# A change to a kernel

A Trainium2 kernel in raw Bass. Each change is traced through the code before it is run; then its result is given, and at the end why.

## The inputs

From the reference program:

~~~python
kernel_name = 'mk_gnn_resnorm_d1_gnn_r32_dfb0d1'
_drawn_inputs = setup_inputs
def setup_inputs(seed: int=0):
    np.random.seed(seed)
    _w = jnp.asarray
    def _rec_inputs():
        import jax
        import jax.numpy as jnp
        _gk = jax.random.key(seed)
        x = 0.0001712 + 1 * jax.random.normal(jax.random.fold_in(_gk, 1), (3125, 16), jnp.float32)
        src = jax.random.randint(jax.random.fold_in(_gk, 2), (100000,), 0, 3125, jnp.int32)
        dst = jax.random.randint(jax.random.fold_in(_gk, 3), (100000,), 0, 3125, jnp.int32)
        _o = jnp.argsort(dst, stable=True)
        src = src[_o]
        dst = dst[_o]
        edge_attr_6 = jax.random.uniform(jax.random.fold_in(_gk, 11), (100000, 6), jnp.float32, 0.0, 1)
        return (x, src, dst, edge_attr_6)
    x, src, dst, edge_attr_6 = _rec_inputs()
    def _L0_gnn_setup():
        import jax, jax.numpy as jnp
        import numpy as np
        LATENT = 16
        KDIM = 128
        EDIM = 6
        DEPTH = 4
        N_NODES = 50000
        N_EDGES = 25000
        def _kernel_net(edge_attr, kW1, kb1, kW2, kb2, kW3, kb3):
            h = jax.nn.gelu(edge_attr @ kW1 + kb1)
            h = jax.nn.gelu(h @ kW2 + kb2)
            return h @ kW3 + kb3
        key = jax.random.key(seed)
        ks = jax.random.split(key, 12)
        inp = {'nodes': jax.random.normal(ks[0], (N_NODES, LATENT), dtype=jnp.float32), 'edge_index': jax.random.randint(ks[1], (2, N_EDGES), 0, N_NODES, dtype=jnp.int64), 'edge_attr': jax.random.uniform(ks[2], (N_EDGES, EDIM), dtype=jnp.float32), 'kW1': jax.random.normal(ks[3], (EDIM, KDIM), dtype=jnp.float32) / np.sqrt(EDIM), 'kb1': jnp.zeros((KDIM,), dtype=jnp.float32), 'kW2': jax.random.normal(ks[4], (KDIM, KDIM), dtype=jnp.float32) / np.sqrt(KDIM), 'kb2': jnp.zeros((KDIM,), dtype=jnp.float32), 'kW3': jax.random.normal(ks[5], (KDIM, LATENT * LATENT), dtype=jnp.float32) / np.sqrt(KDIM), 'kb3': jnp.zeros((LATENT * LATENT,), dtype=jnp.float32), 'root_W': jax.random.normal(ks[6], (DEPTH, LATENT, LATENT), dtype=jnp.float32) / np.sqrt(LATENT), 'root_b': jnp.zeros((DEPTH, LATENT), dtype=jnp.float32)}
        return inp
    _L0_gnn_all = _L0_gnn_setup()
    _L0_gnn_in = {k: v for k, v in _L0_gnn_all.items() if k in ('kW1', 'kb1', 'kW2', 'kb2', 'kW3', 'kb3', 'root_W', 'root_b')}
    del _L0_gnn_all
    return {'x': x, 'src': src, 'dst': dst, 'edge_attr_6': edge_attr_6, 'L0_gnn_kW1': _L0_gnn_in['kW1'], 'L0_gnn_kb1': _L0_gnn_in['kb1'], 'L0_gnn_kW2': _L0_gnn_in['kW2'], 'L0_gnn_kb2': _L0_gnn_in['kb2'], 'L0_gnn_kW3': _L0_gnn_in['kW3'], 'L0_gnn_kb3': _L0_gnn_in['kb3'], 'L0_gnn_root_W': _L0_gnn_in['root_W'], 'L0_gnn_root_b': _L0_gnn_in['root_b']}
def setup_inputs(seed=0):
    import zlib
    import numpy as np
    out = dict(_drawn_inputs(seed))
    spreads = {'L0_gnn_kb1': (0.0, 0.443),
     'L0_gnn_kb2': (0.0, 0.1),
     'L0_gnn_kb3': (0.0, 0.1),
     'L0_gnn_root_b': (0.0, 0.1)}
    factors = {'edge_attr_6': 3.866}
    for name, (base, spread) in spreads.items():
        noise = np.random.default_rng([zlib.crc32(name.encode()), seed]).standard_normal(out[name].shape)
        drawn = base * np.exp(spread * noise) if base else spread * noise
        out[name] = jnp.asarray(drawn.astype(out[name].dtype))
    for name, factor in factors.items():
        out[name] = (out[name] * factor).astype(out[name].dtype)
    return out
~~~

## The kernel

This version passes the check below. Parts that the changes do not touch are left out, as marked.

~~~python
import concourse.bass as bass
from concourse import mybir
# ... lines 3 to 8 stand in the diff
ACT = mybir.ActivationFunctionType
AX = mybir.AxisListType
# ... lines 11 to 16 stand in the diff
    lo = -(-n_nodes // P)
# ... lines 18 to 29 stand in the diff
def at_least(eng, sem, value):
    if not isinstance(value, int) or value > 0:
        eng.wait_ge(sem, value)
def gnn_kernel(nc, x, src, dst, edge_attr, kW1, kb1, kW2, kb2, kW3, kb3, root_W, root_b, consts, out):
    N, LAT = x.shape
    E, ED = edge_attr.shape
    K = kW2.shape[0]
    DEPTH = root_W.shape[0]
    d = layout(N, E, LAT)
    LO, HI, NT, NG, RB = d["LO"], d["HI"], d["NT"], d["NG"], d["RB"]
    cols, ncols = constants(N, E, LAT)
    NW = -(-N // SL)
    FULL, REST = E // P, E % P
    NL = LO * LAT
    NLD = NL + LO
# ... lines 45 to 53 stand in the diff
        def sb(name, shape, dt=F32):
            return ctx.enter_context(nc.sbuf_tensor(name, shape, dt))
        def sem(name):
            return ctx.enter_context(nc.semaphore(name))
        cst = sb("cst", [P, ncols])
        ident = cst[:, cols["ident"][0]:cols["ident"][1]]
        slot_tile = cst[:, cols["slot_tile"][0]:cols["slot_tile"][1]]
        slot = cst[:, cols["slot"][0]:cols["slot"][1]]
        slots = cst[:, cols["slots"][0]:cols["slots"][1]]
# ... lines 63 to 73 stand in the diff
        rb = sb("rb", [P, DEPTH, LAT])
        rows_i = sb("rows_i", [P, 2, RB, P], I32)
        rows_f = sb("rows_f", [P, 2, RB, P])
# ... lines 77 to 80 left out
        wide_any = sb("wide_any", [P, 1])
        narrow = sb("narrow", [P, 1])
# ... lines 83 to 88 stand in the diff
        rel = sb("rel", [P, NT])
        picked = sb("picked", [P, NG, TG])
# ... lines 91 to 95 left out
        attrT = sb("attrT", [P, 4 * P])
        h1 = [sb(f"h1_{b}", [K, 4 * P]) for b in range(2)]
        h2T = [sb(f"h2T_{b}", [K, 4 * P]) for b in range(2)]
# ... lines 99 to 108 stand in the diff
        hot_lo = sb("hot_lo", [P, LO], BF16)
        spread = [sb(f"spread{b}", [P, 3, NLD], BF16) for b in range(2)]
# ... lines 111 to 121 left out
        bank = [ctx.enter_context(nc.psum_tensor(f"bank{i}", [P, 512], F32)) for i in range(8)]
        ps_g = bank[0:2]
# ... lines 124 to 135 stand in the diff
        attr_loaded = first_sem
        attr_turned = sem("attr_turned")
        attrT_ready = sem("attrT_ready")
        mm1_done = sem("mm1_done")
        h1_ready = sem("h1_ready")
        mm2_done = sem("mm2_done")
        h2T_ready = sem("h2T_ready")
        h2_turned = sem("h2_turned")
        h2_ready = sem("h2_ready")
        h2_stored = [sem("h2_stored0"), sem("h2_stored1")]
        h2_loaded = [sem("h2_loaded0"), sem("h2_loaded1")]
        ix_ready = sem("ix_ready")
        gathers_begun = sem("gathers_begun")
# ... lines 149 to 154 stand in the diff
        xsum_copied = sem("xsum_copied")
        slot_done = sem("slot_done")
        hot_ready = sem("hot_ready")
        split_step = sem("split_step")
        slot_read = sem("slot_read")
# ... lines 160 to 168 stand in the diff
                @block.gpsimd
                def _(pool):
                    pool.dma_reset()
                    for s in every:
                        pool.sem_clear(s)
        def setup():
            block = ctx2.enter_context(nc.Block())
            @block.sync
            def _(sp):
# ... lines 178 to 184 stand in the diff
                    sp.dma_start(w1[32 * j:32 * j + ED, :], kW1).then_inc(s_load, 16)
                x_rows = x.rearrange("(h l) f -> h (l f)", l=LO)
                sp.dma_start(x0[0:HI, :, :].rearrange("p l f -> p (l f)"), x_rows).then_inc(s_load, 16)
                sp.dma_start(xn[0:HI, :, :].rearrange("p l f -> p (l f)"), x_rows).then_inc(s_load, 16)
# ... lines 189 to 195 left out
                for w, a in enumerate((src, dst)):
                    whole = FULL // P
                    if whole:
                        sp.dma_start(rows_i[:, w, 0:whole, :],
                                     a[0:whole * P * P].rearrange("(g r e) -> r g e", r=P, e=P)).then_inc(s_rows, 16)
                    more = FULL - whole * P
                    if more:
                        sp.dma_start(rows_i[0:more, w, whole, :],
                                     a[whole * P * P:FULL * P].rearrange("(r e) -> r e", e=P)).then_inc(s_rows, 16)
# ... lines 205 to 211 stand in the diff
                pool.memset(root[:, :, :], 0.0).then_inc(s_fill, 1)
                pool.memset(rows_i[:, 0, :, :], 0).then_inc(s_fill, 1)
                pool.memset(rows_i[:, 1, :, :], int(NOWHERE)).then_inc(s_fill, 1)
                pool.memset(ones[:, :], 1.0).then_inc(s_fill, 1)
# ... lines 216 to 221 stand in the diff
                def link(ins):
# ... lines 223 to 231 stand in the diff
                link(nc.vector.tensor_reduce(most[:, :], real[:, :, :], AX.X, ALU.max))
                link(nc.vector.tensor_tensor(wide[:, :], most[:, :], least[:, :], ALU.subtract))
# ... lines 234 to 237 left out
                for r in range(RB):
                    n = min(P, NT - r * P)
                    at = slice(r * P, r * P + n)
# ... lines 241 to 255 stand in the diff
                    nc.tensor.matmul(bank[r % 2][:, 0:P], ones[:, :], diag[:, r, :], start=True, stop=True)
                    nc.tensor.transpose(bank[r % 2][:, P:2 * P], rows_f[:, 0, r, :], ident)
                    nc.tensor.transpose(bank[r % 2][:, 2 * P:3 * P], rows_f[:, 1, r, :], ident).then_inc(s_mm, 1)
                nc.tensor.matmul(bank[2][:, 0:1], ones[:, :], wide_any[:, :], start=True, stop=True).then_inc(s_mm, 1)
        def windows(new_base):
            with nc.Block() as block:
                @block.vector
                def _(dve):
                    done = [0]
                    def link(ins):
                        done[0] += 1
                        ins.then_inc(s_chain, 1)
                        dve.wait_ge(s_chain, done[0])
# ... lines 269 to 279 left out
                    link(nc.vector.tensor_reduce(node_hi[:, :], below[:, :, :], AX.X, ALU.add))
                    link(nc.vector.tensor_scalar(node_hi[:, :], node_hi[:, :], -1.0, None, ALU.add))
# ... lines 282 to 288 stand in the diff
                step(0, 0, 0)
                step(1, 1, 0)
# ... lines 291 to 297 stand in the diff
                    sp.wait_ge(h2_ready, 4 * (g + 1))
                    sp.dma_start(h2_dram[bass.ds(g * P, P), :], h2[b][:, :, :].rearrange("p t k -> p (t k)"))\
                      .then_inc(h2_stored[b], 16)
                def step(g, b, half):
                    if not with_mlp:
# ... lines 303 to 311 stand in the diff
                                         .rearrange("(t e) f -> e t f", e=P)).then_inc(attr_loaded[b], 16)
                        if REST:
                            sp.dma_start(attr[b][0:REST, t, 0:ED], edge_attr[FULL * P:E, :]).then_inc(attr_loaded[b], 16)
# ... lines 315 to 320 left out
                if with_mlp:
                    store(NG - 1, 0)
                    sp.wait_ge(h2_stored[0], 16 * (NG - NG // 2))
                    sp.wait_ge(h2_stored[1], 16 * (NG // 2))
            last_loads = 16 * (bool(FULL - (NG - 1) * TG) + bool(REST))
# ... lines 326 to 361 stand in the diff
                        nc.scalar.copy(g_sb[b][:, 4 * j:4 * j + 4, :, :].rearrange("k t s i -> k (t s i)"),
                                       ps_g[j % 2][:, :]).then_inc(g_copied, 1)
# ... lines 364 to 369 stand in the diff
                steps = 5
                def spread_slots(g, b):
# ... lines 372 to 390 left out
                    for s in range(3):
                        nc.vector.tensor_tensor(
                            spread[b][:, s, 0:NL].rearrange("p (l o) -> p l o", o=LAT),
                            hot_lo[:, :].unsqueeze(2).to_broadcast([P, LO, LAT]),
                            part[s][:, 0:LAT].unsqueeze(1).to_broadcast([P, LO, LAT]), ALU.mult)
# ... lines 396 to 425 stand in the diff
                            xs[b][:, t, :, :],
# ... lines 427 to 432 stand in the diff
                nc.vector.tensor_tensor(agg[0:HI, :], agg[0:HI, :], ps_agg[0:HI, 0:NLD], ALU.add)
# ... lines 434 to 440 stand in the diff
                    at_least(pe, attrT_ready, g)
                    at_least(pe, xsum_copied, g)
                    for q in range(4):
                        last = nc.tensor.transpose(ps_attr[:, P * q:P * (q + 1)],
                                                   attr[b][:, 4 * q:4 * q + 4, :].rearrange("p t f -> p (t f)"), ident)
                    last.then_inc(attr_turned, 1)
                    pe.wait_ge(attrT_ready, g + 1)
                    for n in range(6):
# ... lines 449 to 459 left out
                        if n >= 2:
# ... lines 461 to 463 left out
                            for q in range(4):
                                last = nc.tensor.transpose(ps_t[:, P * q:P * (q + 1)],
                                                           h2T[m % 2][:, P * q:P * (q + 1)], ident)
                            last.then_inc(h2_turned, 1)
                def scatter(g, b):
                    pe.wait_ge(spread_ready, g + 1)
                    known = isinstance(g, int)
                    for s in range(3):
                        n = NLD if s == 0 else NL
                        last = nc.tensor.matmul(ps_agg[0:HI, 0:n], hot_hi[b][:, :], spread[b][:, s, 0:n],
# ... lines 474 to 484 stand in the diff
                        at_least(pe, g_copied, g * 4 + (j - 1))
                        for t in range(4):
                            last = nc.tensor.matmul(ps_g[j % 2][:, P * t:P * (t + 1)], h2[b][:, 4 * j + t, :],
                                                    xs[b][:, 4 * j + t, :, :].rearrange("p s i -> p (s i)"),
# ... lines 489 to 502 stand in the diff
                        nc.tensor.matmul(ps_slot, g_sb[b][:, :, :, i].rearrange("k t s -> k (t s)"), w3[:, LAT * i:LAT * (i + 1)],
# ... lines 504 to 513 stand in the diff
                def _(dve):
                    done = [0]
                    def link(ins):
                        done[0] += 1
                        ins.then_inc(s_chain, 1)
                        dve.wait_ge(s_chain, done[0])
# ... lines 520 to 532 left out
                    dve.wait_ge(s_mm, 2 * NCB)
                    link(nc.vector.tensor_tensor(pre[0:HI, :, :], pre[0:HI, :, :],
                                                 bank[2][0:HI, 0:NL].rearrange("p (l o) -> p l o", o=LAT), ALU.add))
# ... lines 536 to 541 stand in the diff
                    for c in range(NCB):
                        n = min(CB, NL - c * CB)
                        if c >= 2:
                            pe.wait_ge(s_copied, c)
                        nc.tensor.transpose(bank[c % 2][0:n, 0:HI], xn_f[0:HI, c * CB:c * CB + n],
                                            ident[0:HI, 0:HI]).then_inc(s_mm, 1)
                    for c in range(NCB):
                        n = min(CB, NL - c * CB)
                        pe.wait_ge(s_copied, c + 2)
                        nc.tensor.matmul(bank[2][0:HI, c * CB:c * CB + n], xT[0:n, c, :], root_l[0:n, 0:n],
                                         start=True, stop=True).then_inc(s_mm, 1)
                @block.scalar
                def _(act):
                    act.wait_ge(s_chain, 6)
                    nc.scalar.activation(xn[0:HI, :, :], pre[0:HI, :, :], ACT.Gelu_apprx_tanh).then_inc(s_load, 1)
                @block.sync
                def _(sp):
                    sp.wait_ge(s_load, 1)
# ... lines 560 to 565 stand in the diff
                @block.vector
                def _(dve):
                    done = [0]
                    def link(ins):
                        done[0] += 1
                        ins.then_inc(s_chain, 1)
                        dve.wait_ge(s_chain, done[0])
                    y, m, v = pre[0:HI, :, :], mean[0:HI, :], var[0:HI, :]
                    wide3 = [HI, LO, LAT]
                    link(nc.vector.tensor_tensor(y, x0[0:HI, :, :], xn[0:HI, :, :], ALU.add))
                    link(nc.vector.tensor_reduce(m, y, AX.X, ALU.add))
                    link(nc.vector.tensor_scalar(m, m, 1.0 / LAT, None, ALU.mult))
                    link(nc.vector.tensor_tensor(y, y, m.unsqueeze(2).to_broadcast(wide3), ALU.subtract))
                    link(nc.vector.tensor_tensor(sq[0:HI, :, :], y, y, ALU.mult))
                    link(nc.vector.tensor_reduce(v, sq[0:HI, :, :], AX.X, ALU.add))
                    link(nc.vector.tensor_scalar(v, v, 1.0 / LAT, EPS, ALU.mult, ALU.add))
                    dve.wait_ge(s_mm, 1)
                    link(nc.vector.reciprocal(v, mean[0:HI, :]))
                    link(nc.vector.tensor_tensor(y, y, v.unsqueeze(2).to_broadcast(wide3), ALU.mult))
                @block.scalar
                def _(act):
                    act.wait_ge(s_chain, 7)
                    nc.scalar.activation(mean[0:HI, :], var[0:HI, :], ACT.Sqrt).then_inc(s_mm, 1)
                @block.sync
                def _(sp):
                    sp.wait_ge(s_chain, 9)
                    sp.dma_start(out.rearrange("(h l) f -> h (l f)", l=LO),
                                 pre[0:HI, :, :].rearrange("p l f -> p (l f)")).then_inc(s_rows, 16)
                    sp.wait_ge(s_rows, 16)
        ctx2 = ExitStack()
        with ctx2:
# ... lines 597 to 608 stand in the diff
        update(0)
# ... lines 610 to 616 left out
def constant_table(n_nodes, n_edges, lat):
    import numpy as np
    d = layout(n_nodes, n_edges, lat)
    cols, n = constants(n_nodes, n_edges, lat)
    p = np.arange(P)
    table = np.zeros((P, n), np.float32)
    for name, v in (("ident", np.eye(P)),
                    ("slot_tile", p[:, None] // SL == np.arange(TG)[None]),
                    ("slot", (p % SL)[:, None]),
# ... lines 626 to 632 stand in the diff
    import numpy as np
# ... lines 634 to 647 left out
~~~

## The check

Each version is built for the chip and then run in the instruction-level simulator with its race detector on. The run must end, and the outputs must be finite and agree with the reference within bounds. A version can fail by a data race, a semaphore race, a deadlock, NaN or inf, wrong values, a read of memory that it has not written, or a refusal by the build. The simulator fills memory that was never written with NaN and refuses most reads of bytes that still belong to an earlier tile. The race detector takes semaphore waits and drains, with what follows from them, as order. Queue order serves between TensorE's matmuls and transposes, except in the row-tile case below; on another engine it does not order a compute instruction's write after an earlier compute instruction's read, whatever the distance. It also counts as data races, when nothing orders them, two engines on one PSUM bank and 32-partition quadrant, reads included; two matmuls from different row tiles of one tiling mode into one bank and quadrant; and two Pool instructions in which different Q7 cores both read or both write the same 16 partitions, the cores being counted from each operand's start partition. A wait on an engine's compute instruction covers its earlier compute instructions. Most reads of SBUF or PSUM bytes last written under another tensor's name are refused, padding included.

## Change 1, to the kernel above

~~~diff
--- before.py
+++ after.py
@@ -3,6 +3,7 @@
 from contextlib import ExitStack
 F32 = mybir.dt.float32
 BF16 = mybir.dt.bfloat16
+F16 = mybir.dt.float16
 I32 = mybir.dt.int32
 U32 = mybir.dt.uint32
 ALU = mybir.AluOpType
@@ -11,6 +12,10 @@
 P = 128
 TG = 16
 SL = 8
+PART = 9
+NPICK = 6
+BANK_PICKS = 3
+MAGIC = 1.5 * 2 ** 23
 NOWHERE = 1.0e6
 EPS = 1e-5
 def layout(n_nodes, n_edges, lat):
@@ -18,12 +23,14 @@
     hi = n_nodes // lo
     assert hi * lo == n_nodes and (lat + 1) * lo <= 512
     tiles = -(-n_edges // (P * TG)) * TG
-    return dict(LO=lo, HI=hi, NT=tiles, NG=tiles // TG, RB=-(-tiles // P))
+    return dict(LO=lo, HI=hi, NT=tiles, NG=tiles // TG, RB=-(-tiles // P),
+                NC=-(-n_nodes // (PART * P)))
 def constants(n_nodes, n_edges, lat):
     d = layout(n_nodes, n_edges, lat)
     at, cols = 0, {}
     for name, n in (("ident", P), ("slot_tile", TG), ("slot", 1), ("slots", SL),
-                    ("first_of_hi", d["HI"]), ("his", d["HI"]), ("los", d["LO"])):
+                    ("first_of_hi", d["HI"]), ("his", d["HI"]), ("los", d["LO"]),
+                    ("parts", PART), ("chunk_hi", d["NC"])):
         cols[name] = (at, at + n)
         at += n
     return cols, at
@@ -45,9 +52,12 @@
     PER = TG * LAT
     CB = 8 * LAT
     NCB = -(-NL // CB)
-    PAIRS = (NG - 3) // 2
-    assert NG % 2 == 1 and NG >= 5 and K == P and TG * SL == P
+    NC = d["NC"]
+    PL = PART * LAT
+    PAIRS = (NG - 5) // 2
+    assert NG % 2 == 1 and NG >= 7 and K == P and TG * SL == P
     nodes_dram = nc.dram_tensor("nodes_scratch", (N, LAT), F32).ap()
+    part_dram = nc.dram_tensor("src_part_scratch", (NT, P), F16).ap()
     h2_dram = nc.dram_tensor("h2_scratch", (NG * P, TG * K), F32).ap()
     ctx = ExitStack()
     with ctx:
@@ -63,11 +73,14 @@
         first_of_hi = cst[:, cols["first_of_hi"][0]:cols["first_of_hi"][1]]
         his = cst[:, cols["his"][0]:cols["his"][1]]
         los = cst[:, cols["los"][0]:cols["los"][1]]
+        parts = cst[:, cols["parts"][0]:cols["parts"][1]]
+        chunk_hi = cst[:, cols["chunk_hi"][0]:cols["chunk_hi"][1]]
         ones = sb("ones", [P, P])
+        one_b = sb("one_b", [P, 1], BF16)
         w1 = sb("w1", [P, K])
         w2 = sb("w2", [K, K])
         w3 = sb("w3", [K, LAT * LAT])
-        b3 = sb("b3", [LAT, LAT])
+        b3 = sb("b3", [3 * LAT, LAT])
         b1 = sb("b1", [K, 1])
         b2 = sb("b2", [K, 1])
         root = sb("root", [P, DEPTH, P])
@@ -83,6 +96,11 @@
         flag = sb("flag", [P, 1], I32)
         diag = sb("diag", [P, RB, P])
         src_e = sb("src_e", [P, NT], U32)
+        src_f = sb("src_f", [P, NT])
+        src_hi = sb("src_hi", [P, NT])
+        src_part = sb("src_part", [P, NT])
+        row_hi = sb("row_hi", [P, RB, P])
+        row_hi16 = sb("row_hi16", [P, RB, P], F16)
         dst_e = sb("dst_e", [P, NT])
         base0 = sb("base0", [P, NT])
         base = sb("base", [P, NT])
@@ -99,10 +117,19 @@
         h2 = [sb(f"h2_{b}", [P, TG, K]) for b in range(2)]
         ix = [sb(f"ix{b}", [P, TG], U32) for b in range(2)]
         xe = [sb(f"xe{b}", [P, TG, LAT]) for b in range(2)]
-        in_slot = [sb(f"in_slot{b}", [P, TG, SL]) for b in range(2)]
+        in_slot = [sb(f"in_slot{b}", [P, TG, SL], BF16) for b in range(2)]
+        xp = [sb(f"xp{b}", [P, TG, 3, LAT], BF16) for b in range(2)]
+        x_left = sb("x_left", [P, 2, TG, LAT])
+        hi_all = [sb(f"hi_all{b}", [P, NPICK * P], F16) for b in range(2)]
+        hot_src = [sb(f"hot_src{b}", [P, NC, NPICK * P], BF16) for b in range(2)]
+        hot_part = [sb(f"hot_part{b}", [P, NPICK, PART], BF16) for b in range(2)]
+        masked = sb("masked", [P, NPICK, PART, LAT])
+        table_f = sb("table_f", [P, NC, PL])
+        table_left = sb("table_left", [P, NC, PL])
+        table = sb("table", [P, NC, 3, PL], BF16)
         xs = [sb(f"xs{b}", [P, TG, SL, LAT]) for b in range(2)]
         g_sb = [sb(f"g_sb{b}", [K, TG, SL, LAT]) for b in range(2)]
-        xsum = sb("xsum", [LAT, P])
+        xsum = sb("xsum", [3 * LAT, P])
         part = [sb(f"part{s}", [P, LAT + 1], BF16) for s in range(3)]
         left = [sb(f"left{s}", [P, LAT]) for s in range(2)]
         hot_hi = [sb(f"hot_hi{b}", [P, HI], BF16) for b in range(2)]
@@ -124,12 +151,15 @@
         ps_agg = bank[2]
         ps_slot = bank[3][:, 0:LAT]
         ps_deg = bank[3][:, LAT:LAT + 1]
-        ps_xsum = bank[4][0:LAT, 0:P]
+        ps_xsum = bank[4][0:3 * LAT, 0:P]
         ps_attr, ps_1, ps_2, ps_t = bank[4:8]
+        ps_pick = bank[5:7]
         s_chain = sem("s_chain")
         s_load = sem("s_load")
         s_fill = sem("s_fill")
         s_rows = sem("s_rows")
+        s_hi = sem("s_hi")
+        s_hi_out = sem("s_hi_out")
         s_mm = sem("s_mm")
         s_copied = sem("s_copied")
         first_sem = [sem("attr_loaded0"), sem("attr_loaded1")]
@@ -149,6 +179,12 @@
         gathered = [sem("gathered0"), sem("gathered1")]
         in_slot_ready = sem("in_slot_ready")
         xs_ready = sem("xs_ready")
+        x_split = sem("x_split")
+        hi_loaded = [sem("hi_loaded0"), sem("hi_loaded1")]
+        hot_src_ready = sem("hot_src_ready")
+        picked_done = sem("picked_done")
+        masked_ready = sem("masked_ready")
+        selected = sem("selected")
         g_done = sem("g_done")
         g_copied = sem("g_copied")
         xsum_done = sem("xsum_done")
@@ -160,9 +196,10 @@
         spread_ready = sem("spread_ready")
         scattered = sem("scattered")
         agg_ready = sem("agg_ready")
-        every = [s_chain, s_load, s_fill, s_rows, s_mm, s_copied, *attr_loaded, attr_turned, attrT_ready,
+        every = [s_chain, s_load, s_fill, s_rows, s_hi, s_hi_out, s_mm, s_copied, *attr_loaded, attr_turned, attrT_ready,
                  mm1_done, h1_ready, mm2_done, h2T_ready, h2_turned, h2_ready, *h2_stored, *h2_loaded,
-                 ix_ready, gathers_begun, *gathered, in_slot_ready, xs_ready, g_done, g_copied, xsum_done, xsum_copied,
+                 ix_ready, gathers_begun, *gathered, in_slot_ready, xs_ready, x_split, *hi_loaded,
+                 hot_src_ready, picked_done, masked_ready, selected, g_done, g_copied, xsum_done, xsum_copied,
                  slot_done, hot_ready, split_step, slot_read, spread_ready, scattered, agg_ready]
         def clear_counts():
             with nc.Block() as block:
@@ -178,7 +215,8 @@
                 sp.dma_start(cst[:, :], consts).then_inc(s_load, 16)
                 sp.dma_start(w2[:, :], kW2).then_inc(s_load, 16)
                 sp.dma_start(w3[:, :], kW3).then_inc(s_load, 16)
-                sp.dma_start(b3[:, :], kb3.rearrange("(i o) -> i o", i=LAT)).then_inc(s_load, 16)
+                for s in range(3):
+                    sp.dma_start(b3[LAT * s:LAT * (s + 1), :], kb3.rearrange("(i o) -> i o", i=LAT)).then_inc(s_load, 16)
                 sp.dma_start(b1[:, :], kb1.rearrange("(k a) -> k a", a=1)).then_inc(s_load, 16)
                 sp.dma_start(b2[:, :], kb2.rearrange("(k a) -> k a", a=1)).then_inc(s_load, 16)
                 for j in range(4):
@@ -205,7 +243,14 @@
                     if REST:
                         sp.dma_start(rows_i[more:more + 1, w, whole, 0:REST],
                                      a[FULL * P:E].rearrange("(r e) -> r e", r=1)).then_inc(s_rows, 16)
-                sp.wait_ge(s_load, 16 * 21)
+                sp.wait_ge(s_hi, 1)
+                whole, more = NT // P, NT % P
+                sp.dma_start(part_dram[0:whole * P, :].rearrange("(g r) e -> r g e", r=P),
+                             row_hi16[:, 0:whole, :]).then_inc(s_hi_out, 16) if whole else None
+                if more:
+                    sp.dma_start(part_dram[whole * P:NT, :], row_hi16[0:more, whole, :]).then_inc(s_hi_out, 16)
+                sp.wait_ge(s_load, 16 * 23)
+                sp.wait_ge(s_hi_out, 16 * (bool(whole) + bool(more)))
             n_rows = 16 * 2 * (bool(FULL // P) + bool(FULL % P) + bool(REST))
             @block.gpsimd
             def _(pool):
@@ -216,6 +261,8 @@
                 for b in range(2):
                     pool.memset(attr[b][:, :, :], 0.0)
                 pool.memset(agg[:, :], 0.0)
+                pool.memset(table_f[:, :, :], 0.0)
+                pool.memset(one_b[:, :], 1.0)
             @block.vector
             def _(dve):
                 done = [0]
@@ -223,9 +270,15 @@
                     done[0] += 1
                     ins.then_inc(s_chain, 1)
                     dve.wait_ge(s_chain, done[0])
-                dve.wait_ge(s_load, 16 * 21)
+                dve.wait_ge(s_load, 16 * 23)
                 dve.wait_ge(s_rows, n_rows)
                 link(nc.vector.tensor_copy(rows_f[:, :, :, :], rows_i[:, :, :, :]))
+                def divide(hi, of):
+                    link(nc.vector.tensor_scalar(hi, of, 1.0 / PART, -(PART - 1) / 2 / PART, ALU.mult, ALU.add))
+                    link(nc.vector.tensor_scalar(hi, hi, MAGIC, None, ALU.add))
+                    link(nc.vector.tensor_scalar(hi, hi, -MAGIC, None, ALU.add))
+                divide(row_hi[:, :, :], rows_f[:, 0, :, :])
+                nc.vector.tensor_copy(row_hi16[:, :, :], row_hi[:, :, :]).then_inc(s_hi, 1)
                 link(nc.vector.tensor_reduce(least[:, :], rows_f[:, 1, :, :], AX.X, ALU.min))
                 link(nc.vector.scalar_tensor_tensor(real[:, :, :], rows_f[:, 1, :, :], NOWHERE / 2,
                                                     rows_f[:, 1, :, :], ALU.is_lt, ALU.mult))
@@ -241,15 +294,19 @@
                     dve.wait_ge(s_mm, r + 1)
                     nc.vector.tensor_copy(base0[:, at], bank[r % 2][:, 0:n])
                     nc.vector.tensor_copy(src_e[:, at], bank[r % 2][:, P:P + n])
+                    nc.vector.tensor_copy(src_f[:, at], bank[r % 2][:, P:P + n])
                     nc.vector.tensor_copy(dst_e[:, at], bank[r % 2][:, 2 * P:2 * P + n]).then_inc(s_copied, 1)
                 dve.wait_ge(s_mm, RB + 1)
                 link(nc.vector.tensor_copy(flag[:, :], bank[2][:, 0:1]))
                 link(nc.vector.tensor_scalar(narrow[:, :], bank[2][:, 0:1], 0.5, None, ALU.is_lt))
-                nc.vector.tensor_scalar(base0[:, :], base0[:, :], narrow[:, :], None, ALU.mult)
+                link(nc.vector.tensor_scalar(base0[:, :], base0[:, :], narrow[:, :], None, ALU.mult))
+                divide(src_hi[:, :], src_f[:, :])
+                nc.vector.scalar_tensor_tensor(src_part[:, :], src_hi[:, :], -float(PART), src_f[:, :],
+                                               ALU.mult, ALU.add)
             @block.tensor
             def _(pe):
                 pe.wait_ge(s_fill, 4)
-                pe.wait_ge(s_chain, 7 + RB)
+                pe.wait_ge(s_chain, 10 + RB)
                 for r in range(RB):
                     if r >= 2:
                         pe.wait_ge(s_copied, r - 1)
@@ -282,7 +339,10 @@
                     link(nc.vector.scalar_tensor_tensor(node_lo[:, :], node_hi[:, :], -float(LO), node[:, :],
                                                         ALU.mult, ALU.add))
             clear_counts()
-        def edge_pass(table, with_mlp):
+        def edge_pass(rows, with_mlp):
+            n_pick = 0 if with_mlp else NPICK
+            n_banks = n_pick // BANK_PICKS
+            n_dma = TG - n_pick
             block_ctx = nc.Block()
             block = block_ctx.__enter__()
             def over_groups(eng, step):
@@ -291,7 +351,10 @@
                 with eng.Fori(1, 1 + PAIRS) as h:
                     step(h * 2, 0, h)
                     step(h * 2 + 1, 1, h)
-                step(NG - 1, 0, (NG - 1) // 2)
+                for g in range(NG - 3, NG):
+                    step(g, g % 2, g // 2)
+            def last_group(g):
+                return isinstance(g, int) and g == NG - 1
             @block.sync
             def _(sp):
                 def store(g, b):
@@ -303,9 +366,13 @@
                         at_least(sp, g_done, 4 * (g - 1))
                         sp.dma_start(h2[b][:, :, :].rearrange("p t k -> p (t k)"),
                                      h2_dram[bass.ds(g * P, P), :]).then_inc(h2_loaded[b], 16)
+                        at_least(sp, hot_src_ready, g - 1)
+                        sp.dma_start(hi_all[b][:, :], part_dram[bass.ds(g * TG + n_dma, n_pick), :]
+                                     .rearrange("t e -> (t e)").unsqueeze(0).to_broadcast([P, n_pick * P]))\
+                          .then_inc(hi_loaded[b], 16)
                         return
                     at_least(sp, attr_turned, g - 1)
-                    if isinstance(g, int) and g == NG - 1:
+                    if last_group(g):
                         t = FULL - g * TG
                         if t:
                             sp.dma_start(attr[b][:, 0:t, 0:ED], edge_attr[g * TG * P:FULL * P, :]
@@ -326,36 +393,38 @@
             @block.gpsimd
             def _(pool):
                 def step(g, b, half):
-                    at_least(pool, gathered[b], half * (16 * TG))
+                    at_least(pool, gathered[b], half * (16 * n_dma))
                     nc.gpsimd.tensor_copy(ix[b][:, :], src_e[:, bass.ds(g * TG, TG)]).then_inc(ix_ready, 1)
                     pool.wait_ge(ix_ready, g + 1)
                     at_least(pool, xs_ready, g - 1)
                     at_least(pool, xsum_done, g - 1)
                     pool.sem_inc(gathers_begun, 1)
-                    for t in range(TG):
-                        pool.indirect_dma_start(out=xe[b][:, t, :], out_offset=None, in_=table,
+                    for t in range(n_dma):
+                        pool.indirect_dma_start(out=xe[b][:, t, :], out_offset=None, in_=rows,
                                                 in_offset=bass.IndirectOffsetOnAxis(ap=ix[b][:, t:t + 1], axis=0))\
                             .then_inc(gathered[b], 16)
                 over_groups(pool, step)
-                pool.wait_ge(gathered[0], (NG - NG // 2) * 16 * TG)
-                pool.wait_ge(gathered[1], (NG // 2) * 16 * TG)
+                pool.wait_ge(gathered[0], (NG - NG // 2) * 16 * n_dma)
+                pool.wait_ge(gathered[1], (NG // 2) * 16 * n_dma)
             @block.scalar
             def _(act):
+                def mlp(g):
+                    for n in range(5):
+                        if n < 4:
+                            i = g * 4 + n
+                            act.wait_ge(mm1_done, i + 1)
+                            at_least(act, mm2_done, i - 1)
+                            nc.scalar.activation(h1[n % 2][:, :], ps_1[:, :], ACT.Gelu_apprx_tanh,
+                                                 bias=b1[:, :]).then_inc(h1_ready, 1)
+                        if n > 0:
+                            i, m = g * 4 + (n - 1), n - 1
+                            act.wait_ge(mm2_done, i + 1)
+                            at_least(act, h2_turned, i - 1)
+                            nc.scalar.activation(h2T[m % 2][:, :], ps_2[:, :], ACT.Gelu_apprx_tanh,
+                                                 bias=b2[:, :]).then_inc(h2T_ready, 1)
                 def step(g, b, half):
-                    if with_mlp:
-                        for n in range(5):
-                            if n < 4:
-                                i = g * 4 + n
-                                act.wait_ge(mm1_done, i + 1)
-                                at_least(act, mm2_done, i - 1)
-                                nc.scalar.activation(h1[n % 2][:, :], ps_1[:, :], ACT.Gelu_apprx_tanh,
-                                                     bias=b1[:, :]).then_inc(h1_ready, 1)
-                            if n > 0:
-                                i, m = g * 4 + (n - 1), n - 1
-                                act.wait_ge(mm2_done, i + 1)
-                                at_least(act, h2_turned, i - 1)
-                                nc.scalar.activation(h2T[m % 2][:, :], ps_2[:, :], ACT.Gelu_apprx_tanh,
-                                                     bias=b2[:, :]).then_inc(h2T_ready, 1)
+                    if with_mlp and not last_group(g):
+                        mlp(g + 1)
                     at_least(act, slot_done, g - 1)
                     for j in range(4):
                         act.wait_ge(g_done, g * 4 + (j + 1))
@@ -364,6 +433,8 @@
                     act.wait_ge(xsum_done, g + 1)
                     at_least(act, slot_done, g)
                     nc.scalar.copy(xsum[:, :], ps_xsum).then_inc(xsum_copied, 1)
+                if with_mlp:
+                    mlp(0)
                 over_groups(act, step)
             @block.vector
             def _(dve):
@@ -396,30 +467,57 @@
                     nc.vector.tensor_tensor(spread[b][:, 0, NL:NLD], hot_lo[:, :],
                                             part[0][:, LAT:LAT + 1].to_broadcast([P, LO]), ALU.mult)\
                         .then_inc(spread_ready, 1)
-                def step(g, b, half):
-                    first = isinstance(g, int) and g == 0
-                    if with_mlp:
-                        dve.wait_ge(attr_turned, g + 1)
-                        at_least(dve, mm1_done, g * 4)
-                        nc.vector.tensor_copy(attrT[:, :], ps_attr[:, :]).then_inc(attrT_ready, 1)
-                    if not first:
-                        spread_slots(g - 1, 1 - b)
-                    if with_mlp:
-                        at_least(dve, g_done, 4 * (g - 1))
-                        at_least(dve, h2_stored[b], half * 16)
-                        for j in range(4):
-                            dve.wait_ge(h2_turned, g * 4 + (j + 1))
-                            nc.vector.tensor_copy(
-                                h2[b][:, :, :].rearrange("p (q j) k -> p j q k", j=4)[:, j, :, :],
-                                ps_t[:, :].rearrange("p (q k) -> p q k", k=K)).then_inc(h2_ready, 1)
+                def mlp_copies(g, b, half):
+                    dve.wait_ge(attr_turned, g + 1)
+                    at_least(dve, mm1_done, g * 4)
+                    nc.vector.tensor_copy(attrT[:, :], ps_attr[:, :]).then_inc(attrT_ready, 1)
+                    at_least(dve, g_done, 4 * (g - 1))
+                    at_least(dve, h2_stored[b], half * 16)
+                    for j in range(4):
+                        dve.wait_ge(h2_turned, g * 4 + (j + 1))
+                        nc.vector.tensor_copy(
+                            h2[b][:, :, :].rearrange("p (q j) k -> p j q k", j=4)[:, j, :, :],
+                            ps_t[:, :].rearrange("p (q k) -> p q k", k=K)).then_inc(h2_ready, 1)
+                def hot_sources(g, b, half):
+                    at_least(dve, picked_done, (g - 1) * n_banks)
+                    at_least(dve, selected, (g - 1) * n_banks)
+                    nc.vector.tensor_tensor(
+                        hot_part[b][:, :, :],
+                        src_part[:, bass.ds(g * TG + n_dma, n_pick)].unsqueeze(2).to_broadcast([P, n_pick, PART]),
+                        parts.unsqueeze(1).to_broadcast([P, n_pick, PART]), ALU.is_equal)
+                    dve.wait_ge(hi_loaded[b], half * 16 + 16)
+                    for c in range(NC):
+                        last = nc.vector.tensor_scalar(hot_src[b][:, c, :], hi_all[b][:, :], chunk_hi[:, c:c + 1],
+                                                       None, ALU.is_equal)
+                    last.then_inc(hot_src_ready, 1)
+                def select(g, b, half):
+                    at_least(dve, x_split, (g - 1) * 5)
+                    dve.wait_ge(hot_src_ready, g + 1)
+                    for j in range(n_banks):
+                        t = slice(BANK_PICKS * j, BANK_PICKS * (j + 1))
+                        dve.wait_ge(picked_done, g * n_banks + (j + 1))
+                        at_least(dve, selected, (g - 1) * n_banks + (j + 1))
+                        nc.vector.tensor_tensor(
+                            masked[:, t, :, :],
+                            ps_pick[j][:, 0:BANK_PICKS * PL].rearrange("p (t l f) -> p t l f", t=BANK_PICKS, l=PART),
+                            hot_part[b][:, t, :].unsqueeze(3).to_broadcast([P, BANK_PICKS, PART, LAT]), ALU.mult)\
+                            .then_inc(masked_ready, 1)
+                        dve.wait_ge(masked_ready, g * n_banks + (j + 1))
+                        nc.vector.tensor_reduce(xe[b][:, n_dma + BANK_PICKS * j:n_dma + BANK_PICKS * (j + 1), :],
+                                                masked[:, t, :, :].rearrange("p t l f -> p t f l"), AX.X, ALU.add)\
+                            .then_inc(selected, 1)
+                def slot_products(g, b, half):
                     at_least(dve, xsum_done, g - 1)
+                    at_least(dve, slot_done, g - 1)
                     at_least(dve, g_done, 4 * (g - 1))
                     nc.vector.tensor_tensor(in_slot[b][:, :, :],
                                             rel[:, bass.ds(g * TG, TG)].unsqueeze(2).to_broadcast([P, TG, SL]),
                                             slots.unsqueeze(1).to_broadcast([P, TG, SL]), ALU.is_equal)\
                         .then_inc(in_slot_ready, 1)
                     dve.wait_ge(in_slot_ready, g + 1)
-                    dve.wait_ge(gathered[b], half * (16 * TG) + 16 * TG)
+                    dve.wait_ge(gathered[b], half * (16 * n_dma) + 16 * n_dma)
+                    if n_pick:
+                        dve.wait_ge(selected, (g + 1) * n_banks)
                     for q in range(4):
                         t = slice(4 * q, 4 * q + 4)
                         last = nc.vector.tensor_tensor(
@@ -427,6 +525,32 @@
                             xe[b][:, t, :].unsqueeze(2).to_broadcast([P, 4, SL, LAT]),
                             in_slot[b][:, t, :].unsqueeze(3).to_broadcast([P, 4, SL, LAT]), ALU.mult)
                     last.then_inc(xs_ready, 1)
+                    of = xe[b][:, :, :]
+                    for s in range(3):
+                        nc.vector.tensor_copy(xp[b][:, :, s, :], of).then_inc(x_split, 1)
+                        if s < 2:
+                            dve.wait_ge(x_split, g * 5 + (2 * s + 1))
+                            nc.vector.tensor_tensor(x_left[:, s, :, :], of, xp[b][:, :, s, :], ALU.subtract)\
+                                .then_inc(x_split, 1)
+                            dve.wait_ge(x_split, g * 5 + (2 * s + 2))
+                            of = x_left[:, s, :, :]
+                def step(g, b, half):
+                    if with_mlp and not last_group(g):
+                        mlp_copies(g + 1, 1 - b, half + b)
+                    slot_products(g, b, half)
+                    if not (isinstance(g, int) and g == 0):
+                        spread_slots(g - 1, 1 - b)
+                    if n_pick:
+                        if not last_group(g):
+                            select(g + 1, 1 - b, half + b)
+                        if not isinstance(g, int) or g + 2 < NG:
+                            hot_sources(g + 2, b, half + 1)
+                if with_mlp:
+                    mlp_copies(0, 0, 0)
+                if n_pick:
+                    hot_sources(0, 0, 0)
+                    hot_sources(1, 1, 0)
+                    select(0, 0, 0)
                 over_groups(dve, step)
                 spread_slots(NG - 1, 0)
                 dve.wait_ge(scattered, NG)
@@ -434,7 +558,7 @@
             @block.tensor
             def _(pe):
                 def mlp(g, b, half):
-                    if isinstance(g, int) and g == NG - 1:
+                    if last_group(g):
                         pe.wait_ge(attr_loaded[b], half * 16 + last_loads)
                     else:
                         pe.wait_ge(attr_loaded[b], half * 16 + 16)
@@ -474,11 +598,26 @@
                                                 start=known and g == 0 and s == 0,
                                                 stop=known and g == NG - 1 and s == 2)
                     last.then_inc(scattered, 1)
+                def pick(g, b):
+                    pe.wait_ge(hot_src_ready, g + 1)
+                    for j in range(n_banks):
+                        at_least(pe, selected, (g - 1) * n_banks + (j + 1))
+                        for t in range(BANK_PICKS):
+                            e = (BANK_PICKS * j + t) * P
+                            for c in range(NC):
+                                for s in range(3):
+                                    last = nc.tensor.matmul(ps_pick[j][:, PL * t:PL * (t + 1)],
+                                                            hot_src[b][:, c, e:e + P], table[:, c, s, :],
+                                                            start=(c == 0 and s == 0), stop=(c == NC - 1 and s == 2))
+                        last.then_inc(picked_done, 1)
                 def step(g, b, half):
                     if with_mlp:
-                        mlp(g, b, half)
+                        if not last_group(g):
+                            mlp(g + 1, 1 - b, half + b)
                         pe.wait_ge(h2_ready, 4 * (g + 1))
                     else:
+                        if not last_group(g):
+                            pick(g + 1, 1 - b)
                         pe.wait_ge(h2_loaded[b], half * 16 + 16)
                     pe.wait_ge(xs_ready, g + 1)
                     for j in range(4):
@@ -489,14 +628,15 @@
                                                     start=True, stop=True)
                         last.then_inc(g_done, 1)
                     at_least(pe, xsum_copied, g)
+                    pe.wait_ge(x_split, g * 5 + 5)
+                    if with_mlp and not last_group(g):
+                        pe.wait_ge(attrT_ready, g + 2)
                     for t in range(TG):
-                        last = nc.tensor.matmul(ps_xsum[:, SL * t:SL * (t + 1)], xe[b][:, t, :], in_slot[b][:, t, :],
-                                                start=True, stop=True)
+                        last = nc.tensor.matmul(ps_xsum[:, SL * t:SL * (t + 1)], xp[b][:, t, :, :].rearrange("p s f -> p (s f)"),
+                                                in_slot[b][:, t, :], start=True, stop=True)
                     last.then_inc(xsum_done, 1)
-                    if not (isinstance(g, int) and g == 0):
-                        scatter(g - 1, 1 - b)
                     at_least(pe, split_step, g * 5)
-                    nc.tensor.matmul(ps_deg, in_slot[b][:, :, :].rearrange("p t s -> p (t s)"), ones[:, 0:1],
+                    nc.tensor.matmul(ps_deg, in_slot[b][:, :, :].rearrange("p t s -> p (t s)"), one_b[:, :],
                                      start=True, stop=True)
                     pe.wait_ge(g_copied, g * 4 + 4)
                     for i in range(LAT):
@@ -504,10 +644,37 @@
                                          start=(i == 0), stop=False)
                     pe.wait_ge(xsum_copied, g + 1)
                     nc.tensor.matmul(ps_slot, xsum[:, :], b3[:, :], start=False, stop=True).then_inc(slot_done, 1)
+                    if not (isinstance(g, int) and g == 0):
+                        scatter(g - 1, 1 - b)
+                if with_mlp:
+                    mlp(0, 0, 0)
+                else:
+                    pick(0, 0)
                 over_groups(pe, step)
                 scatter(NG - 1, 0)
             block_ctx.__exit__(None, None, None)
             clear_counts()
+        hi_rows, hi_rest = N // PART, N % PART
+        n_table = bool(hi_rows // P) + bool(hi_rows % P) + bool(hi_rest)
+        def load_table(sp, nodes):
+            whole, more = hi_rows // P, hi_rows % P
+            if whole:
+                sp.dma_start(table_f[:, 0:whole, :], nodes[0:whole * P * PART, :]
+                             .rearrange("(c p l) f -> p c (l f)", p=P, l=PART)).then_inc(s_rows, 16)
+            if more:
+                sp.dma_start(table_f[0:more, whole, :], nodes[whole * P * PART:hi_rows * PART, :]
+                             .rearrange("(p l) f -> p (l f)", l=PART)).then_inc(s_rows, 16)
+            if hi_rest:
+                sp.dma_start(table_f[more:more + 1, whole, 0:hi_rest * LAT], nodes[hi_rows * PART:N, :]
+                             .rearrange("(p l) f -> p (l f)", p=1)).then_inc(s_rows, 16)
+        def split_table(dve, link, loaded):
+            dve.wait_ge(s_rows, loaded)
+            of = table_f[:, :, :]
+            for s in range(3):
+                link(nc.vector.tensor_copy(table[:, :, s, :], of))
+                if s < 2:
+                    link(nc.vector.tensor_tensor(table_left[:, :, :], of, table[:, :, s, :], ALU.subtract))
+                    of = table_left[:, :, :]
         def update(layer):
             with nc.Block() as block:
                 @block.vector
@@ -536,6 +703,7 @@
                     dve.wait_ge(s_copied, 1)
                     link(nc.vector.tensor_tensor(pre[0:HI, :, :], pre[0:HI, :, :],
                                                  rb_l[0:HI, :].unsqueeze(1).to_broadcast([HI, LO, LAT]), ALU.add))
+                    split_table(dve, link, 16 + 16 * n_table)
                 @block.tensor
                 def _(pe):
                     xn_f = xn[:, :, :].rearrange("p l f -> p (l f)")
@@ -560,6 +728,8 @@
                     sp.dma_start(nodes_dram.rearrange("(h l) f -> h (l f)", l=LO),
                                  xn[0:HI, :, :].rearrange("p l f -> p (l f)")).then_inc(s_rows, 16)
                     sp.wait_ge(s_rows, 16)
+                    load_table(sp, nodes_dram)
+                    sp.wait_ge(s_rows, 16 + 16 * n_table)
             clear_counts()
         def finish():
             with nc.Block() as block:
@@ -597,12 +767,28 @@
             setup()
         clear_counts()
         general = nc.values_load(flag[0:1, 0:1], min_val=0, max_val=RB * P)
+        def first_table():
+            with nc.Block() as block:
+                @block.sync
+                def _(sp):
+                    load_table(sp, x)
+                @block.vector
+                def _(dve):
+                    done = [0]
+                    def link(ins):
+                        done[0] += 1
+                        ins.then_inc(s_chain, 1)
+                        dve.wait_ge(s_chain, done[0])
+                    split_table(dve, link, 16 * n_table)
+            clear_counts()
         def other_windows(table):
             with nc.If(general > 0):
                 with nc.Fori(1, NW):
                     windows("next")
                     edge_pass(table, False)
                 windows("first")
+        if NPICK:
+            first_table()
         windows("first")
         edge_pass(x, True)
         other_windows(x)
@@ -626,7 +812,9 @@
                     ("slots", np.arange(SL)[None]),
                     ("first_of_hi", d["LO"] * np.arange(d["HI"])[None]),
                     ("his", np.arange(d["HI"])[None]),
-                    ("los", np.arange(d["LO"])[None])):
+                    ("los", np.arange(d["LO"])[None]),
+                    ("parts", np.arange(PART)[None]),
+                    ("chunk_hi", p[:, None] + P * np.arange(d["NC"])[None])):
         table[:, cols[name][0]:cols[name][1]] = v
     return table
 def kernel(**inputs):
~~~

### Trace

1. The diff, hunk by hunk.
 - Constants and `layout`: `F16`, `PART = 9`, `NPICK = 6`, `NC`; table columns `parts` and `chunk_hi`; `PAIRS = (NG - 5) // 2`; DRAM scratch `part_dram`.
 - Buffers: `one_b`, `b3` at 48 rows, `src_f`, `src_hi`, `src_part`, `row_hi`, `row_hi16`, `xp`, `x_left`, `hi_all`, `hot_src`, `hot_part`, `masked`, `table_f`, `table_left`, `table`; `in_slot` in BF16; `xsum` at 48 rows.
 - PSUM: `ps_xsum` at 48 rows of bank 4; `ps_pick = bank[5:7]`.
 - Semaphores: `s_hi`, `s_hi_out`, `x_split`, `hi_loaded`, `hot_src_ready`, `picked_done`, `masked_ready`, `selected`, all added to `every`.
 - Setup: three `b3` loads, the `part_dram` store, two memsets, `divide`, the chain count, `src_part`.
 - `edge_pass`: three tail steps; `n_dma` gathers in place of `TG`; the MLP moved one group ahead on ACT, DVE and PE; DVE work split into functions; `pick`; `scatter` moved after the slot product.
 - `load_table` and `split_table`, with their use in `update`, and `first_table`.

2. Sizes. N = 3125 and E = 100000 give 2048-edge groups: NT = 784, NG = 49, RB = 7, NC = ceil(3125/1152) = 3, PL = 144. `over_groups` has `step(0, 0, 0)`, `step(1, 1, 0)`, then h = 1..22 covering groups 2..45, then `range(NG - 3, NG)` = 46, 47, 48 with parities 0, 1, 0. All 49 are covered once. `assert NG % 2 == 1 and NG >= 7` holds.

3. Setup loads. Is 23 right? `b3` goes from one DMA to three, so 21 + 2 = 23, matching `sp.wait_ge(s_load, 16 * 23)` and the DVE wait. The three destinations are rows 0-15, 16-31 and 32-47 of `b3`, disjoint. Closed.

4. The setup chain. `divide(row_hi, ...)` adds three links before the real-row work, so PE's `7 + RB` becomes `10 + RB`. The `row_hi16` copy increments `s_hi`, and `sp.wait_ge(s_hi, 1)` precedes the store. NT = 6 * 128 + 16, so there are two stores and the wait is for 32. Rows beyond the loaded ones come from the memset of `rows_i`. Closed.

5. `src_f` into `divide`: the copies from PSUM are unlinked, but the linked `base0` multiply comes after them, and a wait on an engine's compute instruction covers its earlier compute instructions. `src_part` then reads a linked `src_hi`. Closed.

6. `first_table`. `table_f` is zeroed by Pool in the setup block, which ends before `first_table`. `hi_rows` = 347 and `hi_rest` = 2, so whole = 2, more = 91 and there are three DMAs: chunks 0-1, rows 0-90 of chunk 2, and part of row 91. They are disjoint, `n_table` is 3, and `split_table` waits for 48. Each split is linked. Closed.

7. The first edge pass is `edge_pass(x, True)`: `n_pick` = 0, `n_dma` = 16. Pool gathers group 0, then 1, then waits for `xs_ready` of at least 1 at group 2. No pick is issued in this pass. Banks 5 and 6 serve only `ps_1` and `ps_2` here.

8. The MLP prologue. PE runs `mlp(0, 0, 0)`, ACT `mlp(0)` and DVE `mlp_copies(0, 0, 0)`. PE's body is
 `at_least(pe, attrT_ready, g)` and `at_least(pe, xsum_copied, g)`, then the transposes of `attr` into `ps_attr`, `last.then_inc(attr_turned, 1)`, `pe.wait_ge(attrT_ready, g + 1)`.
 At g = 0 both `at_least` calls are skipped because the value is not above 0. DVE waits for `attr_turned` of 1, copies, and sets `attrT_ready` to 1. Four products reach `h2_ready` = 4. The left-out middle of the loop cannot affect the next step's count.

9. Is the look-ahead consistent with the guards inside `mlp`? The first statement of PE's `step(0, 0, 0)` is
 `if not last_group(g): mlp(g + 1, 1 - b, half + b)`, that is `mlp(1, 1, 0)`. `last_group(0)` is false, as NG - 1 = 48.
 Inside, `attr_loaded[1]` of 16 comes from SP's load of group 1. `at_least(pe, attrT_ready, 1)` is met by step 8. `at_least(pe, xsum_copied, 1)` is a real wait, since 1 > 0.

10. Who increments `xsum_copied`? Only ACT: `nc.scalar.copy(xsum[:, :], ps_xsum).then_inc(xsum_copied, 1)`, preceded by `act.wait_ge(xsum_done, g + 1)`. For the first increment `xsum_done` must be 1. It is incremented only by PE's `last.then_inc(xsum_done, 1)`, after the loop over `TG` of `step(0)`, which stands below `mlp(1)` in the same PE program. `clear_counts` leaves the count at 0 at the pass's start.
 So PE waits at `xsum_copied >= 1` for a copy that needs a matmul PE has yet to issue.

11. Did a hunk alter that guard? The PE hunk starting at `def mlp(g, b, half):` changes only `last_group(g)` and ends at the `attr_loaded` waits. The next hunk starts in `scatter`. Both carry the same offset (434 to 558, 474 to 598), so nothing between them was added or removed, and the printed `at_least(pe, xsum_copied, g)` still stands. Formerly `mlp(g)` ran in step g, when groups 0..g-1 had been copied, and count g was reachable. Now `mlp(g + 1)` asks for g + 1 in step g, when at most g copies exist.

12. The other engines, to see whether any increment can still arrive. ACT's step 0 begins with `mlp(1)` and waits for `mm1_done` of 5, which needs PE's `mlp(1)`. DVE's step 0 begins with `mlp_copies(1, 1, 0)` and waits for `attr_turned` of 2, also from PE. DVE therefore never reaches `slot_products(0)`, so `xs_ready` stays 0 and Pool stops at group 2. SP's attribute load for group 3 waits for `attr_turned` of 2. All five stop.

13. Other places. The new wait `pe.wait_ge(attrT_ready, g + 2)` before the `ps_xsum` matmuls protects the read of `ps_attr` in bank 4, and is never reached. In the picking pass, `pick(0)` meets `selected` guards of at most 0, and `hot_sources(0)`, `hot_sources(1)` precede `select(0)`: no cycle shows there, and that pass comes later. In the prefix that does run, bank 4 is written by PE and read by DVE under `attr_turned` and `attrT_ready`, and no xsum access has yet happened, so no race precedes the stop.

14. Weighing. The one fault is certain on every schedule: PE's `mlp(1)` in `step(0)` waits for `xsum_copied` of 1, which depends on PE's own later matmuls. Nothing found in setup, `first_table` or `mlp(0)` fails earlier. The forecast is a deadlock in the first edge pass at group 0.

Verdict before the run: it deadlocks (chance of passing: 3 in 100).

### Result

The version deadlocked.

~~~text
DeadlockException: Deadlock detected!
simulate(): machine quiescent with 13 timeline(s) still parked — deadlock:
  Core 0: PE waits for ACT, ACT waits for PE.
  The program has branches, so an instruction said to be still to come may never run.
  Core 0: PE is stuck at I-1786 (Matmult, kernel.py:568): xsum_copied (Sem138) is 0 and must be >= 1. ACT I-1031 (TensorCopy, kernel.py:435) would add 1, but comes 20 instructions after I-999, where ACT is stuck; 27 more instructions would add to it.
  Core 0: ACT is stuck at I-999 (EventSemaphore, just before kernel.py:417): mm1_done (Sem112) is 4 and must be >= 5. PE I-1792 (Matmult, kernel.py:576) would add 1, but comes 5 instructions after I-1786, where PE is stuck; 23 more instructions would add to it.
  Core 0: PL is stuck at I-699 (EventSemaphore, just before kernel.py:403): xs_ready (Sem127) is 0 and must be >= 1. DVE I-1301 (TensorTensor, kernel.py:523) would add 1, but comes 11 instructions after I-1285, where DVE is stuck; 27 more instructions would add to it.
  Core 0: DVE is stuck at I-1285 (EventSemaphore, just before kernel.py:473): attr_turned (Sem110) is 1 and must be >= 2. PE I-1789 (Matmult, kernel.py:568) would 
~~~

## Trying a fix

Step 10 found this cycle and step 11 its off-by-one: PE sits in `mlp(1)` with `xsum_copied` 0 against 1, ACT with `mm1_done` 4 against 5. `mlp(g)` now runs in step g - 1, so its bank 4 guard must ask for g - 1 copies.

~~~diff
--- before.py
+++ after.py
@@ -564,5 +564,5 @@
                         pe.wait_ge(attr_loaded[b], half * 16 + 16)
                     at_least(pe, attrT_ready, g)
-                    at_least(pe, xsum_copied, g)
+                    at_least(pe, xsum_copied, g - 1)
                     for q in range(4):
                         last = nc.tensor.transpose(ps_attr[:, P * q:P * (q + 1)],
~~~

`mlp(1)` skips the guard; later `mlp(g)` waits for the copy of group g - 2, the last one written to `ps_xsum` by then. Bank 4 thus stays protected, and the later `attrT_ready` wait covers the opposite direction. The counts recounted for both kinds of pass close without a cycle. The risk is a fault the deadlock hid: left-out waits in `spread_slots` with the moved `scatter`, the picking pass, or values. Chance of passing: 82 in 100.

The patched version passed the check.

The run confirms that the guard of `g - 1` ends the deadlock and that both kinds of pass, the picking one included, finish with no race or wrong value in the simulator; the patched version was not run on a chip. It cures the fault: the wait stays and asks for the last copy that bank 4 needs. Nothing is given up, and the look-ahead stays whole. The forecast's recount of both passes rests in part on left-out lines, `spread_slots` among them. So do the calls of the later passes, after `update(0)`, which are among the left-out lines.

## Why change 1 failed

The rule comes from the code: a wait inside a block moved one group ahead must ask for a count that is reachable at its new place and still covers the last use it protects. In the passing kernel `mlp(g)` ran in step g, when g copies could be complete, so the old guard could still be met.

A chip would hang too; the Trainium skill's "Debugging Trainium Hangs" lists unsatisfiable semaphore waits as a cause.

The trace in hindsight. Steps 9 to 11 decided the case and hold, and step 12's stops for ACT, DVE and Pool agree with the message.

Step 12's place for SP, group 3's load, is doubtful. It rests partly on left-out SP lines, and the message is cut before any SP entry. The printed `store(NG - 1, 0)` after the loop suggests that SP's step g stores group g - 1; SP would then likely stop earlier, in step 2, at the store of group 1, which waits for `h2_ready` of 8 while the count is 4. Step 8 passed over left-out lines; `mm1_done` at 4 and `attr_turned` at 1 agree with a finished `mlp(0)`.

Step 13's reading of the picking pass was not reached in the failing version; the pass of the patched version bears it out, in the simulator only.

To carry over. When a block is moved one iteration ahead on an in-order queue, recompute every wait inside it against the counts reachable at its new place, above all counts that depend on later instructions of the same queue, and check that each lowered count still covers the last use that the wait protects.
